# A change to a kernel

A Trainium2 kernel in raw Bass. Each change is traced through the code before it is run; then its result is given, and at the end why.

## The inputs

From the reference program:

~~~python
kernel_name = 'mk_gnn_ffn_d2_gnn_r32_2df3e9'
~~~

The reference program's inputs, by name, type and shape:

~~~text
x: float32 [3125, 256]
src: int32 [53125]
dst: int32 [53125]
edge_weight1: float32 [53125, 1]
L0_gnn_Wq: float32 [256, 256]
L0_gnn_Wk: float32 [256, 256]
L0_gnn_Wv: float32 [256, 256]
L0_gnn_Wp: float32 [256, 256]
L0_gnn_bp: float32 [256]
L0_gnn_ln1_g: float32 [256]
L0_gnn_ln1_b: float32 [256]
L0_gnn_ln2_g: float32 [256]
L0_gnn_ln2_b: float32 [256]
L0_gnn_W1: float32 [256, 1024]
L0_gnn_b1: float32 [1024]
L0_gnn_W2: float32 [1024, 256]
L0_gnn_b2: float32 [256]
L0_ffn_router_w: float32 [8, 256]
L0_ffn_w1: float32 [8, 256, 256]
L0_ffn_b1: float32 [8, 256]
L0_ffn_w2: float32 [8, 256, 256]
L0_ffn_b2: float32 [8, 256]
L1_gnn_W0: float32 [256, 256]
L1_gnn_b0: float32 [256]
L1_gnn_g0: float32 [256]
L1_gnn_beta0: float32 [256]
L1_gnn_W1: float32 [256, 256]
L1_gnn_b1: float32 [256]
L1_gnn_g1: float32 [256]
L1_gnn_beta1: float32 [256]
L1_ffn_Wr: float32 [256, 8]
L1_ffn_br: float32 [8]
L1_ffn_ln_g: float32 [8, 256]
L1_ffn_ln_b: float32 [8, 256]
L1_ffn_W1: float32 [8, 256, 1024]
L1_ffn_b1: float32 [8, 1024]
L1_ffn_W2: float32 [8, 1024, 256]
L1_ffn_b2: float32 [8, 256]
~~~

## The kernel

This version passes the check below. Parts that the changes do not touch are left out, as marked.

~~~python
import math
import numpy as np
import concourse.bass as bass
from concourse import mybir
from contextlib import ExitStack
F32 = mybir.dt.float32
F16 = mybir.dt.float16
F32R = mybir.dt.float32r
I32 = mybir.dt.int32
U16 = mybir.dt.uint16
ALU = mybir.AluOpType
ACT = mybir.ActivationFunctionType
# ... lines 13 to 22 left out
GT = 2
GTURN = 8
# ... lines 25 to 39 left out
GK = -(-(NT * -(-ET // GT) + 2 * GTURN) // P)
# ... lines 41 to 44 left out
KVW = QW + D
# ... lines 46 to 81 left out
F_KBASE = F_GRPW + GK * NT
F_END = F_KBASE + NW
def constants():
    c = np.zeros((P, C_END), np.float32)
    p = np.arange(P)
    c[:, C_IDENT:C_IDENT + P] = np.eye(P)
    c[:, C_IOTA:C_IOTA + P] = p
    c[:, C_TRI:C_TRI + P] = p[:, None] < p[None, :]
    c[:, C_ONES:C_ONES + P] = 1
    c[:, C_WBASE:C_WBASE + NT + 1] = P * np.arange(NT + 1)
    row = p[:, None] + P * np.arange(NT)
    c[:, C_VALID:C_VALID + NT] = row < N
    trash = np.where(row[:, :, None] < N, 0, NSLOT + row[:, :, None] - (NT - 1) * P + P * np.arange(TOPK))
    c[:, C_TRASH:C_TRASH + NT * TOPK] = trash.reshape(P, -1)
    c[:, C_RANK:C_RANK + NT * NEXP] = np.tile(NEXP - np.arange(NEXP), NT)
    c[:, C_WCOL] = p
    c[:, C_COUNT:C_COUNT + NO + 1] = np.arange(NO + 1)
    c[:, C_GROUP:C_GROUP + NGRP] = GN * np.arange(NGRP) + GN - 1
    c[:, C_NEAR:C_NEAR + NGRP] = P - (GN * np.arange(NGRP) + GN - 1)
    c[:, C_UNIT:C_UNIT + UNITS] = UNIT_LO[:UNITS]
    return c
def edge_constants():
    c = np.zeros((P, F_END), np.float32)
    c[:, F_TILE1:F_TILE1 + ETP] = np.arange(ETP) + 1
    c[:, F_TILER:F_TILER + ETP] = ETP - np.arange(ETP)
    c[:, F_GRP:F_GRP + GK] = np.arange(P)[:, None] * GK + np.arange(GK)
    c[:, F_GRPW:F_GRPW + GK * NT] = np.tile(np.arange(NT), GK)
    c[:, F_KBASE:F_KBASE + NW] = P * np.arange(NW)
    return c
class Chain:
    def __init__(self, eng, sem):
        self.eng, self.sem, self.n = eng, sem, 0
    def __call__(self, ins):
        ins.then_inc(self.sem, 1)
        self.n += 1
        self.eng.wait_ge(self.sem, self.n)
def over_tiles(eng, step, count=NT):
    step(0, 0, 0, True, False)
    step(1, 1, 0, True, False)
    with eng.Fori(1, (count - 1) // 2) as i:
        step(2 * i, 0, i, False, False)
        step(2 * i + 1, 1, i, False, False)
    step(count - 1, 0, (count - 1) // 2, False, True)
def over_tiles_by_four(eng, step):
    for b in range(4):
        step(b, b, 0, True, False)
    with eng.Fori(1, NT // 4) as i:
        for b in range(4):
            step(4 * i + b, b, i, False, False)
    step(NT - 1, 0, NT // 4, False, True)
def over_pairs(eng, pairs, step):
    step(0, 0, 0, True, False)
    step(1, 1, 0, True, False)
    with eng.Fori(1, pairs) as i:
        step(2 * i, 0, i, False, False)
        step(2 * i + 1, 1, i, False, False)
def over_odd(eng, pairs, step):
    step(0, 0, 0, True, False)
    step(1, 1, 0, True, False)
    step(2, 0, 1, False, False)
    with eng.Fori(1, pairs) as i:
        step(2 * i + 1, 1, i, False, False)
        step(2 * i + 2, 0, i + 1, False, False)
def wait_if(eng, sem, value):
    if not isinstance(value, int) or value > 0:
        eng.wait_ge(sem, value)
def recycle_semaphores(nc):
    nums = sorted(set(nc.released_uncleared_semaphores))
    runs = []
    for n in nums:
        if runs and runs[-1][1] == n:
            runs[-1][1] = n + 1
        else:
            runs.append([n, n + 1])
    with nc.Block() as block:
        @block.gpsimd
        def _(pool):
            for lo, hi in runs:
                pool.sem_clear(range(lo, hi))
def own_or_first(n):
    return n if n >= TOGETHER else n - n % GN
def back_of(n, turn):
    return 16 * TOPK * turn * (1 if n >= TOGETHER else GN)
SOFTWARE = (["amax_kv_in"] + [f"kv_in{r}" for r in range(GTURN)] +
            [f"scattered{layer}_{g}" for layer, count in ((0, NGRP), (1, UNITS)) for g in range(count)] +
            [f"y_in{n}" for n in range(NT) if n == own_or_first(n)])
def at(i, n=1):
    return bass.ds(i, n)
def column(ap, n):
    return ap[:, at(n)]
def finish_ln(k, tag):
    nc, ST = k["nc"], k["ST"]
    with ExitStack() as s:
        tmp = s.enter_context(nc.sbuf_tensor("ln_tmp" + tag, [P, 5, NT + 1], F32))
        msum, diff, m2, sq, std = (tmp[:, j, :] for j in range(5))
        var = k["VAR"][:]
        step = s.enter_context(nc.semaphore("ln_step" + tag))
        var_ready = s.enter_context(nc.semaphore("ln_var_ready" + tag))
        std_ready = s.enter_context(nc.semaphore("ln_std_ready" + tag))
        block = s.enter_context(nc.Block())
        @block.vector
        def _(dve):
            link = Chain(dve, step)
            dve.tensor_tensor(msum, ST[:, :, 1], ST[:, :, 4], ALU.add).then_inc(step, 1)
            dve.tensor_tensor(diff, ST[:, :, 1], ST[:, :, 4], ALU.subtract).then_inc(step, 1)
            link.n = 2
            link(dve.tensor_tensor(m2, ST[:, :, 2], ST[:, :, 5], ALU.add))
            link(dve.tensor_tensor(sq, diff, diff, ALU.mult))
            link(dve.tensor_scalar(m2, m2, 1.0 / D, None, ALU.mult))
            dve.scalar_tensor_tensor(out=var, in0=sq, scalar=0.25, in1=m2, op0=ALU.mult,
                                     op1=ALU.add).then_inc(var_ready, 1)
            dve.wait_ge(std_ready, 1)
            link(dve.reciprocal(k["RSTD"][:], std))
            link(dve.scalar_tensor_tensor(out=k["NMR"][:], in0=msum, scalar=-0.5, in1=k["RSTD"][:],
                                          op0=ALU.mult, op1=ALU.mult))
        @block.scalar
        def _(act):
            act.wait_ge(var_ready, 1)
            act.activation(std, var, ACT.Sqrt, bias=k["EPSC"][:, 0:1]).then_inc(std_ready, 1)
def front(k):
    nc, a, C, ST, X, QX = k["nc"], k["a"], k["C"], k["ST"], k["X"], k["QX"]
    TC = ETP // TCH
    PARTS = ((0, 6), (6, 15), (15, NT))
    HR = 4
    ident, ones = C[:, C_IDENT:C_IDENT + P], C[:, C_ONES:C_ONES + P]
    with ExitStack() as s:
        def sb(name, shape, dt=F32):
            return s.enter_context(nc.sbuf_tensor(name, shape, dt))
        def sem(name):
            return s.enter_context(nc.semaphore(name))
        dsti = sb("dst_int", [P, ETP], I32)
        nfirst, nspan, ncnt = sb("nar_first", [NW, 1]), sb("nar_span", [NW, 1], I32), sb("nar_cnt", [NW, 1])
        nspanf = sb("nar_span_f", [NW, 1])
        nrows = sb("nar_rhs", [NW, 2, NW])
        ntab, ninc, nzero = sb("nar_table", [1, 2, NW]), sb("nar_inc", [1, 2, NW // 2]), sb("nar_zero", [1, NW])
        nfrom, nto = sb("nar_from", [NW, 1]), sb("nar_to", [NW, 1])
        wlo, whi = sb("win_lo", [TC, TCH]), sb("win_hi", [TC, TCH])
        dlo, dhi = sb("diag_lo", [TC, TCH, TC]), sb("diag_hi", [TC, TCH, TC])
        ge, both = sb("win_ge", [NW, ETP]), sb("win_both", [NW, ETP])
        last1, firstr = sb("last_plus1", [NW, 1]), sb("first_rev", [NW, 1])
        span, cnt = sb("win_span", [NT, 1]), sb("win_cnt", [NT, 1])
        spani, cnti = sb("win_span_i", [NT, 1], I32), sb("win_cnt_i", [NT, 1], I32)
        both2 = sb("win_rhs", [NT, 2, NT])
        ws = sb("win_start_cnt", [P, 2, NT])
        zero = sb("win_zero", [P, NT])
        cinc, base = sb("win_cinc", [P, NT]), sb("win_base", [P, NT])
        big = sb("grp_big", [P, GK, NT])
        wv, tv = sb("grp_w", [P, GK]), sb("grp_t", [P, GK])
        table = sb("grp_table", [P, GK], I32)
        pairf, pairi = sb("pair_f", [1, 1]), sb("pair_i", [1, 1], I32)
        w = sb("qkv_w", [P, KD, 3 * D])
        ln = sb("ln_tmp0", [P, 5, NT + 1])
        hs = [sb(f"h_row{b}", [P, D]) for b in range(HR)]
        hT = [sb(f"hT{b}", [P, KD, P]) for b in range(2)]
        kv = [sb(f"kv_out{b}", [P, KVW]) for b in range(HR)]
        sq = [sb(f"qk_square{b}", [P, 2 * D]) for b in range(HR)]
        norm = sb("qk_norm", [P, NT, 2 * HEADS])
        srcf, quarter, dlow = sb("src_f", [P, ETP]), sb("src_quarter", [P, ETP]), sb("dst_window", [P, ETP])
        count, countf, nought, smod, key = k["COUNT"], k["COUNTF"], k["NOUGHT"], k["SMOD"], k["KEY"]
        pD = s.enter_context(nc.psum_tensor("p_dst", [P, 4 * P], F32))
        pLo = s.enter_context(nc.psum_tensor("p_lo", [NW, 4 * P], F32))
        pHi = s.enter_context(nc.psum_tensor("p_hi", [NW, 4 * P], F32))
        pT = s.enter_context(nc.psum_tensor("p_hT", [P, 4, P], F32))
        pQ = [s.enter_context(nc.psum_tensor(f"p_q{b}", [P, 2 * D], F32)) for b in range(2)]
        pKV = [s.enter_context(nc.psum_tensor(f"p_kv{b}", [P, 2 * D], F32)) for b in range(2)]
        pN, pW = pD[:, 0:2 * NW], pD[:, 2 * NW:2 * NW + 2 * NT]
        edge_const_in = sem("edge_const_in")
# ... lines 249 to 313 left out
        def _(dve):
# ... lines 315 to 407 left out
            link(dve.scalar_tensor_tensor(out=span[:], in0=last1[0:NT, :], scalar=float(GT - 1 - ETP),
                                          in1=firstr[0:NT, :], op0=ALU.add, op1=ALU.add))
            link(dve.tensor_scalar(spani[:], span[:], 0.0, None, ALU.max))
            link(dve.tensor_scalar(cnti[:], spani[:], GT.bit_length() - 1, None, ALU.arith_shift_right))
# ... lines 412 to 433 left out
            link(dve.scalar_tensor_tensor(out=base[:], in0=base[:], scalar=-float(GT), in1=ws[:, 0, :],
# ... lines 435 to 451 left out
            link(dve.scalar_tensor_tensor(out=tv[:], in0=grp, scalar=float(GT), in1=tv[:],
# ... lines 453 to 458 left out
            link(dve.tensor_scalar(pairi[:], cinc[0:1, NT - 1:NT], float(GTURN - 1), None, ALU.add))
            link(dve.tensor_scalar(k["GTURNS"][:], pairi[:], GTURN.bit_length() - 1, None, ALU.arith_shift_right))
# ... lines 461 to 586 left out
def adjacency(k):
# ... lines 588 to 590 left out
    with ExitStack() as s:
        def sb(name, shape, dt=F32):
            return s.enter_context(nc.sbuf_tensor("adj_" + name, shape, dt))
        def sem(name):
            return s.enter_context(nc.semaphore("adj_" + name))
# ... lines 596 to 635 left out
        def _(dve):
            link = Chain(dve, step)
            for b in range(2):
                dve.sem_inc(used[b], 1)
# ... lines 640 to 664 left out
            link(dve.tensor_scalar(runs[:, 0:1], k["GTURNS"][:], float(GTURN), -1.0, ALU.mult, ALU.add))
            link(dve.memset(runs[:, 1:2], float(GT - 1)))
# ... lines 667 to 675 left out
        def _(pe):
            def window(w, b, i):
                p = b % 2
                _, m, v0 = chunks_of(pe, ENG.PE, w)
                def add_nothing(first):
                    for c in range(2):
                        mm = pe.matmul(pA[p][:, c, 4 * P - 1:4 * P], nought[:], count[:, 0:1], start=first, stop=not first)
                    return mm
                pe.wait_ge(evicted, w + 1)
                add_nothing(True)
                with pe.Fori(0, m) as j:
                    for n in range(CHUNK):
                        if n == CHUNK - 1:
                            pe.wait_ge(last_made[p], v0 + j + 1)
                        elif n < 2 or n == 3:
                            pe.wait_ge(made[p], (v0 + j) * (CHUNK // 2) + (n + 1) // 2 + 1)
                        for c in range(2):
                            mm = pe.matmul(pA[p][:, c, 0:QS // 2], ohk[p][:, n, :],
                                           ohs[p][:, n, c * (QS // 2):(c + 1) * (QS // 2)], start=False, stop=False)
                    mm.then_inc(used[p], 1)
                add_nothing(False).then_inc(summed, 1)
            over_windows(pe, window)
        @block.scalar
        def _(act):
            act.sem_inc(evicted, 2)
            for b in range(TURN):
                act.sem_inc(stored[b], 16)
            def last_onehot(w, b):
                p = b % 2
                f, m, v0 = chunks_of(act, ENG.Activation, w)
                with act.Fori(0, m) as j:
                    t = nc.s_assert_within(f + CHUNK * j + CHUNK - 1, 0, ETP + CHUNK - 1,
                                           skip_runtime_bounds_check_because=WITHIN)
                    act.wait_ge(used[p], v0 + j + 1)
                    act.activation(far[p][:], countf[:], ACT.Square, scale=-1.0,
                                   bias=column(smod, t)).then_inc(far_ready[p], 1)
                    act.wait_ge(far_ready[p], v0 + j + 1)
                    act.activation(ohs[p][:, CHUNK - 1, :], far[p][:], ACT.Relu, bias=C[:, C_ONES:C_ONES + 1],
                                   scale=-1.0).then_inc(last_made[p], 1)
            def evict(w, b, turn):
                act.wait_ge(stored[b], 16 * turn + 16)
                act.wait_ge(summed, w + 1)
                act.copy(out[b][:].rearrange("p (c s) -> p c s", c=2), pA[b % 2][:, :, 0:QS // 2]).then_inc(evicted, 1)
            act.wait_ge(all_ready, 1)
            act.activation(bound[:, 0:2], mostall[:, 0:2], ACT.Sqrt).then_inc(root_ready, 1)
            last_onehot(0, 0)
            with act.Fori(0, NW // TURN - 1) as i:
                for b in range(TURN):
                    last_onehot(TURN * i + b + 1, (b + 1) % TURN)
                    evict(TURN * i + b, b, i)
            for w in range(NW - TURN, NW):
                if w + 1 < NW:
                    last_onehot(w + 1, (w + 1) % TURN)
                evict(w, w % TURN, w // TURN)
def normalise(eng, k, out, rows, n):
    return eng.tensor_scalar(out, rows, column(k["RSTD"], n), column(k["NMR"], n), ALU.mult, ALU.add)
def heads(ap):
    return ap.rearrange("p (h c) -> p h c", c=HD + 1)
def group_of(nc, engine, table, u):
    packed, = table_values(nc, engine, table, u, [GPACK * (NT + 1) - 1])
    why = "the chip computed the table within these bounds"
    return (nc.s_assert_within(packed & (GPACK - 1), 0, ET, skip_runtime_bounds_check_because=why),
            nc.s_assert_within(packed >> (GPACK.bit_length() - 1), 0, NT, skip_runtime_bounds_check_because=why))
def attention_edges(k):
    nc, a, C, QX, ACC = k["nc"], k["a"], k["C"], k["QX"], k["ACC"]
    ident, where = C[:, C_IDENT:C_IDENT + P], k["WHERE"]
    ENG = mybir.EngineType
    RING = GTURN
    SOON = RING - 1
    with ExitStack() as s:
        def sb(name, shape, dt=F32):
            return s.enter_context(nc.sbuf_tensor(name, shape, dt))
        def sem(name):
            return s.enter_context(nc.semaphore(name))
        kv = [sb(f"kv_pair{r}", [P, GT, KVW]) for r in range(RING)]
        idx = [sb(f"gather_idx{r}", [P, GT], I32) for r in range(RING)]
        spare = k["R"][:].rearrange("p n d -> p (n d)")
        oh = [spare[:, GT * P * r:GT * P * (r + 1)].rearrange("p (j q) -> p j q", q=P) for r in range(RING)]
        dist = [sb(f"dst_distance{q}", [P, GT, P]) for q in range(2)]
        oht = [sb(f"onehot_turned{q}", [P, GT, P]) for q in range(2)]
        prod = sb("qk_prod", [P, GT, QW])
        red = [sb(f"qk_sum{q}", [P, GT, HEADS]) for q in range(2)]
        wv = [spare[:, GT * (P * RING + VWC * v):GT * (P * RING + VWC * (v + 1))].rearrange("p (j c) -> p j c", c=VWC)
              for v in range(4)]
        pQ = [s.enter_context(nc.psum_tensor(f"p_edge_q{q}", [P, GT, 4 * P], F32)) for q in range(2)]
        pT = [s.enter_context(nc.psum_tensor(f"p_turned{q}", [P, 4, P], F32)) for q in range(2)]
        pA = [s.enter_context(nc.psum_tensor(f"p_sums{q}", [P, 4 * P], F32)) for q in range(2)]
        kv_in, idx_ready = [k[f"kv_in{r}"] for r in range(RING)], sem("idx_ready")
        tally = sem("tally")
        oh_ready, turned, oht_ready, q_ready = sem("oh_ready"), sem("oh_turned"), sem("oht_ready"), sem("q_ready")
        prod_ready, red_ready, exp_ready, wv_ready = (sem("prod_ready"), sem("red_ready"), sem("exp_ready"),
                                                      sem("wv_ready"))
        sums_ready, acc_done, dist_ready = sem("pair_sums_ready"), sem("acc_done"), sem("dist_ready")
        block = s.enter_context(nc.Block())
        def over_pairs_of_tiles(eng, step):
            turns = eng.value_load(k["GTURNS"][0:1, 0:1], min_val=2, max_val=NG // GTURN - 1)
            for r in range(RING):
                step(r, r, 0, True)
            with eng.Fori(1, turns) as i:
                for r in range(RING):
                    step(RING * i + r, r, i, False)
            return turns
        @block.gpsimd
# ... lines 779 to 786 stand in the diff
        @block.vector
        def _(dve):
            def weigh(u, r):
                dve.wait_ge(exp_ready, u + 1)
                dve.tensor_tensor(wv[r % 4][:, :, 0:D].rearrange("p j (h c) -> p j h c", c=HD),
                                  kv[r][:, :, QW:KVW].rearrange("p j (h c) -> p j h c", c=HD),
                                  wv[r % 4][:, :, D:VW].unsqueeze(3).to_broadcast([P, GT, HEADS, HD]),
                                  ALU.mult).then_inc(wv_ready, 1)
            def fetch(u, r):
                t, _ = group_of(nc, ENG.DVE, k["GROUPS"], u)
                dve.tensor_copy(idx[r][:], k["SRC"][:, at(t, GT)]).then_inc(idx_ready, 1)
            def accumulate(u, q, sums, before):
                _, w = group_of(nc, ENG.DVE, k["GROUPS"], u)
                dve.wait_ge(sums_ready, sums)
                dve.wait_ge(acc_done, before)
                dve.tensor_tensor(ACC[:, at(w), :], ACC[:, at(w), :], pA[q][:, 0:VWC].unsqueeze(1),
                                  ALU.add).then_inc(acc_done, 1)
            def step(u, r, i, first):
                q = r % 2
                dve.wait_ge(kv_in[r], 16 * GT * (i + 1))
                dve.wait_ge(q_ready, u + 1)
                wait_if(dve, red_ready, u)
                dve.tensor_tensor(prod[:], kv[r][:, :, 0:QW], pQ[q][:, :, 0:QW], ALU.mult).then_inc(prod_ready, 1)
                if not (first and r == 0):
                    weigh(u - 1, (r - 1) % RING)
                fetch(u + SOON, (r + SOON) % RING)
                dve.wait_ge(prod_ready, u + 1)
                wait_if(dve, exp_ready, u - 1)
                dve.tensor_reduce(red[q][:].rearrange("p j h -> p (j h)"),
                                  prod[:].rearrange("p j (h c) -> p (j h) c", c=HD + 1), AX.X,
                                  ALU.add).then_inc(red_ready, 1)
                if not (first and r < 3):
                    accumulate(u - 3, 1 - q, u, u + 1)
            for v in range(4):
                dve.memset(wv[v][:, :, VW:VWC], 1.0)
            dve.sem_inc(acc_done, 4)
            for u in range(SOON):
                fetch(u, u)
            n = over_pairs_of_tiles(dve, step)
            weigh(RING * n - 1, RING - 1)
            accumulate(RING * n - 3, 1, RING * n, RING * n + 1)
            accumulate(RING * n - 2, 0, RING * n + 1, RING * n + 2)
            accumulate(RING * n - 1, 1, RING * n + 2, RING * n + 3)
        @block.scalar
        def _(act):
            def onehots(u, r, q):
                t, w = group_of(nc, ENG.Activation, k["GROUPS"], u)
                wait_if(act, oh_ready, u - 1)
                for j in range(GT):
                    ins = act.activation(dist[q][:, j, :], where[:, at(w), :].squeeze(1), ACT.Square, scale=-1.0,
                                         bias=column(k["DST"], t + j))
                ins.then_inc(dist_ready, 1)
                act.wait_ge(dist_ready, u + 1)
                wait_if(act, sums_ready, u - 5)
                act.activation(oh[r][:], dist[q][:], ACT.Relu, bias=C[:, C_ONES:C_ONES + 1],
                               scale=-1.0).then_inc(oh_ready, 1)
            def copy_turned(u, q):
                act.wait_ge(turned, u + 1)
                wait_if(act, q_ready, u - 1)
                act.copy(oht[q][:], pT[q][:, 0:GT, :]).then_inc(oht_ready, 1)
            def step(u, r, i, first):
                q = r % 2
                t, _ = group_of(nc, ENG.Activation, k["GROUPS"], u)
                copy_turned(u + 2, q)
                act.wait_ge(red_ready, u + 1)
                wait_if(act, sums_ready, u - 1)
                for j in range(GT):
                    ins = act.activation(wv[r % 4][:, j, D:VW], red[q][:, j, :], ACT.Exp, scale=1.0 / math.sqrt(HD),
                                         bias=column(k["BIAS"], t + j))
                ins.then_inc(exp_ready, 1)
                onehots(u + 4, (r + 4) % RING, q)
            act.activation(red[0][:, 0, 0:1], k["EPSC"][:], ACT.Exp)
            onehots(0, 0, 0)
            onehots(1, 1, 1)
            copy_turned(0, 0)
            copy_turned(1, 1)
            onehots(2, 2, 0)
            onehots(3, 3, 1)
            over_pairs_of_tiles(act, step)
        @block.tensor
        def _(pe):
            def turn(u, r, q):
                pe.wait_ge(oh_ready, u + 1)
                wait_if(pe, oht_ready, u - 1)
                for j in range(GT):
                    mm = pe.transpose(pT[q][:, j, :], oh[r][:, j, :], ident)
                mm.then_inc(turned, 1)
            def spread_q(u, q):
                _, w = group_of(nc, ENG.PE, k["GROUPS"], u)
                pe.wait_ge(oht_ready, u + 1)
                wait_if(pe, prod_ready, u - 1)
                for j in range(GT):
                    mm = pe.matmul(pQ[q][:, j, 0:QW], oht[q][:, j, :], QX[:, at(w), :].squeeze(1), start=True,
                                   stop=True)
                mm.then_inc(q_ready, 1)
            def sum_up(u, r, q, weighed):
                pe.wait_ge(wv_ready, weighed)
                pe.wait_ge(acc_done, u + 3)
                for j in range(GT):
                    mm = pe.matmul(pA[q][:, 0:VWC], oh[r][:, j, :], wv[r % 4][:, j, :], start=(j == 0), stop=(j == GT - 1))
                mm.then_inc(sums_ready, 1)
            def step(u, r, i, first):
                q = r % 2
                spread_q(u + 2, q)
                turn(u + 3, (r + 3) % RING, 1 - q)
                if not (first and r < 2):
                    sum_up(u - 2, (r - 2) % RING, q, u - 1)
            pe.sem_inc(sums_ready, 2)
# ... lines 895 to 902 left out
def attention_max(k):
# ... lines 904 to 906 left out
    with ExitStack() as s:
        def sb(name, shape, dt=F32):
            return s.enter_context(nc.sbuf_tensor("amax_" + name, shape, dt))
        def sem(name):
            return s.enter_context(nc.semaphore("amax_" + name))
        idx, kv = sb("idx", [P, 1], I32), sb("kv", [P, KVW])
# ... lines 913 to 919 left out
        idx_ready, tally, kv_in = sem("idx_ready"), sem("tally"), k["amax_kv_in"]
# ... lines 921 to 924 left out
        def over_edge_tiles(eng, step_of):
            groups = eng.value_load(k["MAXRUNS"][0:1, 0:1], min_val=1, max_val=NG)
            tiles = eng.value_load(k["MAXRUNS"][0:1, 1:2], min_val=1, max_val=GT)
            with eng.Fori(0, groups) as g:
                with eng.Fori(0, tiles) as j:
                    step_of(GT * g + j, g, j)
        @block.gpsimd
        def _(pool):
            def tile(v, g, j):
                t, _ = group_of(nc, mybir.EngineType.Pool, k["GROUPS"], g)
                pool.wait_ge(tile_done, v + 1)
                pool.sem_inc(tally, 1)
                pool.tensor_copy(idx[:], k["SRC"][:, at(t + j)]).then_inc(idx_ready, 1)
                pool.wait_ge(idx_ready, v + 1)
                pool.sem_inc(tally, 1)
                pool.indirect_dma_start(kv[:], None, a["kv"], bass.IndirectOffsetOnAxis(
                    ap=idx[:, 0:1], axis=0)).then_inc(kv_in, 16)
            over_edge_tiles(pool, tile)
        @block.vector
        def _(dve):
            STEPS = 7
            def tile(v, g, j):
# ... lines 947 to 952 left out
                dve.sem_inc(oh_ready, 1)
# ... lines 954 to 956 left out
                dve.wait_ge(kv_in, 16 * v + 16)
# ... lines 958 to 969 left out
                dve.sem_inc(tile_done, 1)
            dve.sem_inc(tile_done, 1)
            dve.memset(most[:], -FAR).then_inc(step, 1)
            dve.wait_ge(step, 1)
            dve.sem_inc(step, -1)
# ... lines 975 to 991 left out
def attention_out(k):
    nc, a, C, X, ACC, R, ST = k["nc"], k["a"], k["C"], k["X"], k["ACC"], k["R"], k["ST"]
    ident = C[:, C_IDENT:C_IDENT + P]
    with ExitStack() as s:
        def sb(name, shape, dt=F32):
            return s.enter_context(nc.sbuf_tensor(name, shape, dt))
        def sem(name):
            return s.enter_context(nc.semaphore(name))
# ... lines 1000 to 1015 left out
        def _(dve):
# ... lines 1017 to 1025 left out
            def step(n, b, i, first, last):
# ... lines 1027 to 1032 left out
                if not first or b:
# ... lines 1034 to 1049 left out
        def _(act):
            def step(n, b, i, first, last):
# ... lines 1052 to 1056 left out
        def _(pe):
# ... lines 1058 to 1063 left out
            def step(n, b, i, first, last):
# ... lines 1065 to 1074 left out
def ffn_blocks(k, ln2):
# ... lines 1076 to 1087 left out
    with ExitStack() as s:
        def sb(what, shape, dt=F32):
            return s.enter_context(nc.sbuf_tensor("ffn" + what, shape, dt))
        def sem(what):
            return s.enter_context(nc.semaphore("ffn" + what))
# ... lines 1093 to 1123 left out
        def _(dve):
# ... lines 1125 to 1140 left out
            def step(j, b, i, first, last):
# ... lines 1142 to 1208 left out
        def _(act):
            def step(j, b, i, first, last):
                if not first:
# ... lines 1212 to 1231 left out
        def _(pe):
# ... lines 1233 to 1239 left out
            def step(j, b, i, first, last):
# ... lines 1241 to 1266 left out
        def sem(name):
            return stack.enter_context(nc.semaphore(tag + name))
# ... lines 1269 to 1410 left out
def moe_route(k, layer):
# ... lines 1412 to 1415 left out
    with ExitStack() as s:
        def sb(name, shape, dt=F32):
            return s.enter_context(nc.sbuf_tensor(tag + name, shape, dt))
        def sem(name):
            return s.enter_context(nc.semaphore(tag + name))
# ... lines 1421 to 1423 left out
        m1, m2, rank, wsum = (sb(n, [P, NT]) for n in ("first", "second", "rank", "wsum"))
        member, cum, slot = sb("member", bytok), k["RUN"], sb("slot", byexp)
        before = sb("before", bytok)
# ... lines 1427 to 1533 left out
class Order:
    def __init__(self, k, stack, tag, p_keys, p_rows):
# ... lines 1536 to 1545 left out
        self.first, self.by = sb("first_tile", [1, NB]), sb("needed_by", [1, NGRP, NB])
# ... lines 1547 to 1550 left out
    def vector(self, dve):
# ... lines 1552 to 1592 left out
        link(dve.tensor_copy(self.first[:], self.p_rows[0:1, NB:2 * NB]))
        link(dve.tensor_copy(k["WHEN"][:], self.p_rows[0:1, 2 * NB:3 * NB]))
        link(dve.tensor_tensor(self.by[:], self.first[:].unsqueeze(1).to_broadcast(shape),
# ... lines 1596 to 1630 left out
def experts(k, layer):
# ... lines 1632 to 1640 left out
    RING = 8
    with ExitStack() as s:
        def sb(what, shape, dt=F32):
            return s.enter_context(nc.sbuf_tensor(tag + what, shape, dt))
        def sem(what):
            return s.enter_context(nc.semaphore(tag + what))
# ... lines 1647 to 1671 left out
        tally, residual = sem("tally"), sem("residual")
# ... lines 1673 to 1685 left out
        def _(sp):
            def load_rows(j, b, used):
# ... lines 1688 to 1690 left out
                sp.sem_inc(tally, 1)
                sp.wait_ge(landed, group)
                sp.sem_inc(tally, 1)
# ... lines 1694 to 1697 left out
            def store(j, b, ready):
                slot, _ = block_of(nc, mybir.EngineType.SP, k, j)
                sp.wait_ge(y_ready, ready)
                sp.sem_inc(tally, 1)
                sp.dma_start(slots_out[at(slot)].squeeze(0), y[b][:]).then_inc(y_out[b], 16)
            def light_step(j, b, i, first, last):
                load_rows(j + 1, 1 - b, j)
                _, e = block_of(nc, mybir.EngineType.SP, k, j)
                if not first:
                    sp.wait_ge(y_ready, j - 1)
                    sp.sem_inc(tally, 1)
                load_rest(e, b)
            def step(j, b, i, first, last):
                e = load_rows(j, b, j - 1)
                if first:
                    load_rest(e, b)
                if not first:
                    sp.wait_ge(y_done, j - 1)
                    sp.sem_inc(tally, 1)
                if layer and (not first or j == 1):
                    sp.dma_start(pack[b][:, 0:G], a[name][at(e), :, 0:G].squeeze(0)).then_inc(pack_in[b], 16)
                if not first:
# ... lines 1720 to 1741 left out
            for landed_, count in [(y_out[0], n + 1), (y_out[1], n), (rows_in[0], n + 1), (rows_in[1], n + 1),
                                   (rest_in[0], n + 1), (rest_in[1], n + 1 if layer else n)]:
                sp.wait_ge(landed_, 16 * count)
                sp.sem_inc(tally, 1)
# ... lines 1746 to 1754 left out
        def _(pool):
            for n in range(NT):
                pool.wait_ge(normed_ready, n + 1)
                for j in range(TOPK):
                    pool.indirect_dma_start(a["slots_in"], bass.IndirectOffsetOnAxis(ap=k["SLOT"][:, n, j:j + 1], axis=0),
                                            normed[:, n, :], None).then_inc(scattered[n // GN], 16)
                if n % GN == GN - 1 and n >= GN:
                    pool.wait_ge(scattered[n // GN - 1], 16 * TOPK * GN)
                    pool.sem_inc(landed, 1)
            for g in range(NT // GN - 1, NGRP):
                pool.wait_ge(scattered[g], 16 * TOPK * min(GN, NT - GN * g))
                pool.sem_inc(landed, 1)
            pool.wait_ge(order.ready, 1)
            pool.wait_ge(slots_ready, 2)
            for g in range(NGRP):
                pairs = pool.value_load(k["NEED"][0:1, g:g + 1], min_val=1, max_val=NBLK // 2)
                pool.wait_ge(y_out[0], 16 * (pairs + 1))
                pool.sem_inc(tally, 1)
                pool.wait_ge(y_out[1], 16 * pairs)
                pool.sem_inc(tally, 1)
                for n in range(GN * g, min(GN * g + GN, NT)):
                    for j in range(TOPK):
                        pool.indirect_dma_start(back[:, n, j, :], None, a["slots_out"], bass.IndirectOffsetOnAxis(
                            ap=k["CSLOT"][:, n, j:j + 1], axis=0)).then_inc(back_in[n], 16)
# ... lines 1779 to 1781 left out
        def _(dve):
# ... lines 1783 to 1793 left out
            def step(j, b, i, first, last):
# ... lines 1795 to 1798 left out
                wait_if(dve, y_out[b], 16 * i if not first else 0)
# ... lines 1800 to 1849 left out
        def _(act):
# ... lines 1851 to 1853 left out
            def step(j, b, i, first, last):
                if layer:
                    if not first:
# ... lines 1857 to 1879 left out
        def _(pe):
# ... lines 1881 to 1887 left out
            def step(j, b, i, first, last):
# ... lines 1889 to 1930 left out
def graph_and_experts(k):
# ... lines 1932 to 1945 left out
    RING, SUMS = 4, 8
# ... lines 1947 to 1953 left out
    with ExitStack() as s:
        def sb(name, shape, dt=F32):
            return s.enter_context(nc.sbuf_tensor("ge_" + name, shape, dt))
        def sem(name):
            return s.enter_context(nc.semaphore("ge_" + name))
# ... lines 1959 to 2004 left out
        member, cum, before = ([carve(NEXP, COUNT[ph]) for ph in range(2)] for _ in range(3))
# ... lines 2006 to 2014 left out
        limit, end, begin, last, first, key, past, full, early, pos, shift, word, unit = (carve(1) for _ in range(13))
        unit_of, diag, less, hit = carve(UNITS), carve(P), carve(NB), carve(NO)
        fresh = carve(NO)
        nearest, by, need = carve(NO), carve(NGRP, NO), carve(NGRP)
# ... lines 2019 to 2047 left out
        landed, tally, pack_in, rows_in = sem("landed"), sem("tally"), sems("pack_in", 2), sems("rows_in", 2)
# ... lines 2049 to 2074 left out
        def _(sp):
# ... lines 2076 to 2091 left out
            def load_rows(j, b, used):
# ... lines 2093 to 2095 left out
                sp.sem_inc(tally, 1)
                sp.wait_ge(landed, group)
                sp.sem_inc(tally, 1)
# ... lines 2099 to 2104 left out
            def store(j, b, ready):
                place, _ = block_of(nc, mybir.EngineType.SP, k, j)
                sp.wait_ge(out_ready, ready)
                sp.sem_inc(tally, 1)
                sp.dma_start(slots_out[at(place)].squeeze(0), out[b]).then_inc(y_out[b], 16)
            def step_of(j, b, i):
                e = load_rows(j, b, j - 1)
                sp.wait_ge(e_done, j - 1)
                sp.sem_inc(tally, 1)
# ... lines 2114 to 2134 left out
            for landed_, count in [(y_out[0], n + 1), (y_out[1], n), (rows_in[0], n + 1), (rows_in[1], n + 1),
                                   (rest_in[0], n + 1), (rest_in[1], n + 1)]:
                sp.wait_ge(landed_, 16 * count)
                sp.sem_inc(tally, 1)
# ... lines 2139 to 2261 left out
        def _(pool):
# ... lines 2263 to 2270 left out
            for ph in range(2):
                pool.wait_ge(slots_ready, 2 * ph + 1)
                units = [u for u in range(UNITS) if SPAN[ph][0] <= UNIT_LO[u] < SPAN[ph][1]]
                for u in units:
                    for n in range(UNIT_LO[u], UNIT_LO[u + 1]):
                        pool.wait_ge(normed_ready, n + 1)
                        for j in range(TOPK):
                            pool.indirect_dma_start(a["slots_in"], bass.IndirectOffsetOnAxis(
                                ap=k["SLOT"][:, n, j:j + 1], axis=0), normed[:, n, :], None).then_inc(scattered[u], 16)
                    if u > units[0]:
                        pool.wait_ge(scattered[u - 1], 16 * TOPK * (UNIT_LO[u] - UNIT_LO[u - 1]))
                        pool.sem_inc(landed, 1)
                pool.wait_ge(scattered[units[-1]], 16 * TOPK * (UNIT_LO[units[-1] + 1] - UNIT_LO[units[-1]]))
                pool.sem_inc(landed, 1)
            pool.wait_ge(order_ready, 2)
            pool.wait_ge(slots_ready, 4)
            for g in range(NGRP):
                turns = pool.value_load(k["NEED"][0:1, g:g + 1], min_val=1, max_val=NO // 2 - 1)
                pool.wait_ge(y_out[0], 16 * (turns + 1))
                pool.sem_inc(tally, 1)
                pool.wait_ge(y_out[1], 16 * turns)
                pool.sem_inc(tally, 1)
                for n in range(GN * g, min(GN * g + GN, NT)):
                    for j in range(TOPK):
                        pool.indirect_dma_start(back[j][:, n, :], None, a["slots_out"], bass.IndirectOffsetOnAxis(
                            ap=k["CSLOT"][:, n, j:j + 1], axis=0)).then_inc(back_in[n], 16)
# ... lines 2297 to 2299 left out
        def _(dve):
# ... lines 2301 to 2536 left out
            def late_keys():
# ... lines 2538 to 2557 left out
                tile_of(begin[:, 0:1], first, ohA, cell, ALU.is_le)
                link(dve.tensor_scalar(past, binc[1][:, NEXP - 1:NEXP], pid, None, ALU.is_le))
                link(dve.tensor_scalar(word, early, -1.0, 1.0, ALU.mult, ALU.add))
                link(dve.tensor_tensor(word, word, first, ALU.mult))
# ... lines 2562 to 2569 left out
                link(dve.tensor_scalar(first, first, -1.0, float(P), ALU.mult, ALU.add))
                link(dve.tensor_scalar(past, past, -1.0, 1.0, ALU.mult, ALU.add))
                link(dve.tensor_tensor(first, first, past, ALU.mult))
# ... lines 2573 to 2751 left out
        def _(pe):
# ... lines 2753 to 2836 left out
            def sort_rows(ph):
                n = NO if ph else AHEAD
                third = first[:, 0:1] if ph else ones[:, 0:1]
# ... lines 2840 to 2952 left out
def expert_packs(w1, b1, g, b, w2, b2):
    out = []
    for e in range(len(w1)):
        out.append(np.concatenate([chunks(w1[e]).reshape(P, -1), chunks(w2[e]).reshape(P, -1), cols(b1[e]),
                                   cols(g[e]), cols(b[e]), spread(b2[e])], axis=1))
    return np.stack(out)
def layout(inputs):
# ... lines 2960 to 2965 left out
    return {
# ... lines 2967 to 2970 left out
        "w_qkv": chunks(np.concatenate([i["L0_gnn_Wq"], i["L0_gnn_Wk"], i["L0_gnn_Wv"]], axis=1)),
# ... lines 2972 to 2983 left out
def program(nc, a):
    with ExitStack() as life:
# ... lines 2986 to 2988 left out
        for name in SOFTWARE:
# ... lines 2990 to 3045 left out
~~~

## The check

Each version is built for the chip and then run in the instruction-level simulator with its race detector on. The run must end, and the outputs must be finite and agree with the reference within bounds. A version can fail by a data race, a semaphore race, a deadlock, NaN or inf, wrong values, a read of memory that it has not written, or a refusal by the build. The simulator fills memory that was never written with NaN and refuses most reads of bytes that still belong to an earlier tile. The race detector takes semaphore waits and drains, with what follows from them, as order. Queue order serves between TensorE's matmuls and transposes, except in the row-tile case below; on another engine it does not order a compute instruction's write after an earlier compute instruction's read, whatever the distance. It also counts as data races, when nothing orders them, two engines on one PSUM bank and 32-partition quadrant, reads included; two matmuls from different row tiles of one tiling mode into one bank and quadrant; and two Pool instructions in which different Q7 cores both read or both write the same 16 partitions, the cores being counted from each operand's start partition. A wait on an engine's compute instruction covers its earlier compute instructions. Most reads of SBUF or PSUM bytes last written under another tensor's name are refused, padding included.

## Change 1, to the kernel above

~~~diff
--- before.py
+++ after.py
@@ -779,8 +779,12 @@
         def _(pool):
             def step(u, r, i, first):
                 pool.wait_ge(idx_ready, u + 1)
-                pool.sem_inc(tally, 1)
                 for j in range(GT):
+                    if r > 0:
+                        pool.wait_ge(kv_in[r - 1], 16 * GT * i + 16 * (j + 1))
+                    elif not first:
+                        pool.wait_ge(kv_in[RING - 1], 16 * GT * i - 16 * (GT - 1 - j))
+                    pool.sem_inc(tally, 1)
                     pool.indirect_dma_start(kv[r][:, j, :], None, a["kv"], bass.IndirectOffsetOnAxis(
                         ap=idx[r][:, j:j + 1], axis=0)).then_inc(kv_in[r], 16)
             over_pairs_of_tiles(pool, step)
~~~

### Trace

1. The diff has one hunk, in the Pool block of `attention_edges`.
 - The single `pool.sem_inc(tally, 1)` per step moves into the `j` loop, so it runs GT = 2 times per step.
 - For `r > 0`, each `j` gains `pool.wait_ge(kv_in[r - 1], 16 * GT * i + 16 * (j + 1))`.
 - For `r == 0` after the first turn, each `j` gains a wait on `kv_in[RING - 1]` at `16 * GT * i - 16 * (GT - 1 - j)`.
 - The gathers, their destinations `kv[r][:, j, :]` and their increments of 16 on `kv_in[r]` are unchanged. RING = GTURN = 8.

2. Arithmetic of the new values.
 - First turn, i = 0: r = 0 has no new wait. r = 1 waits for `kv_in[0]` at 16 for j = 0 and 32 for j = 1. r = 7 waits on `kv_in[6]` at 16 and 32.
 - Turn i = 1: r = 0 waits on `kv_in[7]` at 32 - 16 = 16, then 32, which are the totals from turn 0. r = 1 waits on `kv_in[0]` at 48, then 64.
 - Last turn, i = turns - 1: r = 7 waits on `kv_in[6]` at 32i + 16 and 32i + 32.
 Every value is within what the preceding group's two gathers raise, so no count is unreachable.

3. Can the waits form a cycle? The increments of `kv_in[r - 1]` come from gathers issued earlier on the same Pool stream. Those need only `idx_ready` and older gathers. DVE's prologue gives `idx_ready` 7 increments through `fetch(u, u)`, and `step` fetches u + 7 after it has seen `kv_in[r]` at full count. Pool's u = 7 therefore needs only DVE's step 0, which needs group 0's gathers, issued long before. No cycle arises here.

4. Are the buffers still protected? `idx_ready` at u + 1 still precedes both gathers of group u. Refilling `kv[r]` needs `fetch(u + 8)`, issued in DVE step u + 1, after `weigh(u, r)` in that step. The added waits only delay gathers. DVE still reads after `dve.wait_ge(kv_in[r], 16 * GT * (i + 1))`, the full count, so its data order is unchanged.

5. `tally` is only incremented in this block as printed. Whether a left-out line waits on it cannot be seen, but the name is local to `attention_edges` and its printed engine blocks hold no wait on it. The left-out tail of the TensorE block is not judged.

6. Which increments can meet the j = 0 wait? Group 0 issues gather (0,0) and gather (0,1) back to back: for u = 0 nothing but `sem_inc` stands between them. Both carry `.then_inc(kv_in[0], 16)`. Then u = 1, j = 0 waits for `kv_in[0]` at 16. Both gathers can be in flight, and together they raise the semaphore to 32. The value 16 may come from gather (0,0) whole, from gather (0,1) whole, or from partial counts of both.

7. Does the Pool queue order the two completions? The Trainium skill's DMA page says each of the 16 engines posts its own +1 and an intermediate value does not tell which bytes landed. It also says two in-flight DMAs sharing a semaphore let a wait pass before the earlier one has fully landed. Nothing orders DMAs across the engines. So issue order does not make 16 mean "gather 0".

8. Do the later waits prevent the overlap? For u = 1, gather (1,0) follows `kv_in[0]` at 16, and gather (1,1) follows `kv_in[0]` at 32. Neither waits for (1,0). At u = 2, j = 0 the wait is for `kv_in[1]` at 16, with (1,0) and (1,1) both outstanding. In a middle trip, u = 8i + 3, the wait is for `kv_in[2]` at 32i + 16, again with two candidates. The wrap to r = 0 does the same at 32i - 16. Every j = 0 wait is ambiguous; every j = 1 wait is a full count and sound.

9. Is the ambiguity harmless to data? Nothing read by Pool depends on which gather landed, so values and buffers stay right. The fault is the wait itself: different increments can satisfy it. The previous waits on `kv_in` asked for full groups only.

10. Weighing: no deadlock, bad access or wrong value follows. The first fault is met at u = 1, j = 0, where `kv_in[0]` at 16 can be reached by either of two unordered gathers. The forecast is a semaphore race report; the remaining doubt is whether the detector treats gathers of one Pool queue as completing in order.

Verdict before the run: it fails with a semaphore race (chance of passing: 15 in 100).

### Result

The version failed with a semaphore race.

~~~text
SemaphoreRace: Pool (I-2551) waits for semaphore $101 kv_in0 >= 16, which can be met by Pool (I-2544) (incremented it to 16) and also by Pool (I-2548) (incremented it to 32): on hardware the wait may pass after either.
~~~

## Trying a fix

Steps 6 to 8 found it: I-2551 is the wait at u = 1, j = 0 for `kv_in0` at 16; I-2544 and I-2548 are group 0's gathers. A repair can ask only for full groups, at the wrap too; new semaphores are then unnecessary.

~~~diff
--- before.py
+++ after.py
@@ -782,7 +782,7 @@
                 for j in range(GT):
                     if r > 0:
-                        pool.wait_ge(kv_in[r - 1], 16 * GT * i + 16 * (j + 1))
+                        pool.wait_ge(kv_in[r - 1], 16 * GT * (i + 1))
                     elif not first:
-                        pool.wait_ge(kv_in[RING - 1], 16 * GT * i - 16 * (GT - 1 - j))
+                        pool.wait_ge(kv_in[RING - 1], 16 * GT * i)
                     pool.sem_inc(tally, 1)
                     pool.indirect_dma_start(kv[r][:, j, :], None, a["kv"], bass.IndirectOffsetOnAxis(
~~~

Both gathers of the preceding group are now needed for every wait, and that semaphore's next increments come from gathers issued later on Pool, after the wait, so none can stand in. At most GT = 2 gathers stay in flight. The counts are those of the old j = 1 waits, all issued earlier, so no deadlock arises. The second wait of each step is redundant but harmless. The remaining doubt is a fault in left-out lines. Chance of passing: 93 in 100.

The patched version passed the check.

The pass confirms that full-group counts remove the ambiguity; data and timing on a chip stay untested, as the patched version was not run on one. The patch cures the fault with more order than the change asked for: gather (u, 0) now also waits for (u - 1, 1), so gathers of adjacent groups no longer overlap. The wait at j = 1 keeps its old count and adds nothing. The `r == 0` line was not tested alone. Asking for full groups is not the only repair: by the rule below, a semaphore for each gather, with DVE waiting for both, would also remove the ambiguity and keep that overlap.

## Why change 1 failed

The deciding rule is settled: an increment that a wait does not count is safe if it is ordered after the wait or after the increments counted, and the second gather's was neither. Before the change, the printed wait on these semaphores was DVE's `16 * GT * (i + 1)`, the full sum.

On a chip the early wait could really pass, but by the code only gather pacing depends on it: DVE still needed both gathers, and refills still followed `idx_ready`. So only the checker objects (not run on a chip).

The trace in hindsight. The forecast of the failure was right. Steps 6 and 7 decided it, and both hold. Step 2 is wrong to call the 16 at the wrap a total from turn 0: it is half of that total. The message settles step 10's doubt, since gathers of one Pool queue are not taken as completing in order. Step 5 rested partly on left-out lines about `tally`, and no result needs or contradicts it. The patched version bears out step 8's reading that full counts are sound.

To carry over. When a change adds a wait for part of the total that several in-flight DMAs raise on one semaphore, check whether each increment that the wait does not count is ordered after the wait or after the increments that it counts; where one is ordered after neither, order it, give each DMA its own semaphore or wait for the full sum.
